# Decoder layer with attention, Mamba scan and ternary-weight feed-forward block

A Trainium2 kernel in Tile, and a series of changes to it. Each change is traced through the code, then its result is given.

The kernel projects values, then queries and keys, computes softmax and splat attention for sixteen groups of four heads, and ends with a feed-forward block per batch. Two generators, `mam` and `quant`, are advanced by `follow()` after each pair of value tiles and at the yields of the main streams, so Mamba steps and weight quantisation are interleaved with the projections and the attention. TensorE fills PSUM tiles under the tags `s`, `av`, `den` and `m`; ScalarE and VectorE read them, GpSimd adds elementwise work, and DMAs carry stages through DRAM tiles such as `qst`, `vd`, `accd` and `guq`. The framework orders accesses to each tile by the order in which the code writes them and hands a slot on only after every access to its previous tile.

## The inputs

The reference program's inputs, by name, type and shape:

~~~text
x: float32 [4, 512, 512]
ctx_1024: float32 [4, 512, 256]
L0_attn_Wq: float32 [512, 512]
L0_attn_Wk: float32 [512, 512]
L0_attn_Wv: float32 [512, 512]
L0_attn_Wo: float32 [512, 512]
L0_attn_splat_positions: float32 [16, 8, 32]
L0_attn_splat_directions: float32 [16, 8, 32]
L0_attn_splat_log_scales: float32 [16, 8]
L0_attn_splat_log_amplitudes: float32 [16, 8]
L0_attn_directional_strength: float32 []
L0_attn_gsa_strength: float32 []
L0_xattn_in_proj_w: float32 [512, 256]
L0_xattn_conv_w: float32 [512, 4]
L0_xattn_conv_b: float32 [512]
L0_xattn_x_proj_w: float32 [48, 512]
L0_xattn_dt_proj_w: float32 [512, 16]
L0_xattn_dt_proj_b: float32 [512]
L0_xattn_A_log: float32 [512, 16]
L0_xattn_D: float32 [512]
L0_ffn_w_gate_up: float32 [4096, 512]
L0_ffn_w_proj: float32 [512, 2048]
~~~

## The kernel

This version passes the check below.

~~~python
import math
from contextlib import ExitStack
import numpy as np
import concourse.bass as bass
import concourse.tile as tile
from concourse import mybir
from concourse.masks import make_identity
from concourse._compat import with_exitstack
F32 = mybir.dt.float32
F32R = mybir.dt.float32r
BF16 = mybir.dt.bfloat16
F16 = mybir.dt.float16
I16 = mybir.dt.int16
AF = mybir.ActivationFunctionType
ALU = mybir.AluOpType
AX = mybir.AxisListType
PSUM = bass.MemoryType.PSUM
DRAM = bass.MemoryType.DRAM
B, S, HID = 4, 512, 512
NH, NS, D = 16, 8, 32
DM, DI, NST, DTR = 256, 512, 16, 16
FH = 2048
P = 128
XS = 2048.0
LN_EPS = 1e-5
RMS_EPS = float(np.finfo(np.float32).eps)
SM = 1.0 / math.sqrt(D)
def _shape_constants():
    r = np.arange(P)
    rc, rj = r // 32, (r // 8) % 4
    m4 = (rj[:, None] == np.arange(4)[None, :]).astype(np.float32)
    selc = np.zeros((P, 4, P), np.float32)
    for c in range(4):
        for j in range(4):
            selc[32 * j + c, c, 32 * j : 32 * j + 32] = 1.0
    dmap = np.zeros((P, P), np.float32)
    dmap[r, 32 * rj + rc] = 1.0
    onesel = np.zeros((P, 4, 32), np.float32)
    for c in range(4):
        onesel[:, c, c] = 1.0
    onesel[:, 0, 4:] = 1.0
    onesbd = (r[:, None] // 32 == np.arange(32)[None, :] // 8).astype(np.float32)
    return np.ascontiguousarray(
        np.concatenate(
            [m4, selc.reshape(P, -1), dmap, dmap.T, onesel.reshape(P, -1), onesbd], axis=1
        )
    )
def bc(ap, shape):
    return ap.to_broadcast(shape)
@with_exitstack
def tile_decoder_layer(
    ctx: ExitStack,
    tc: tile.TileContext,
    x: bass.AP,
    xT: bass.AP,
    ctxT: bass.AP,
    wq: bass.AP,
    wk: bass.AP,
    wv: bass.AP,
    wo: bass.AP,
    pos: bass.AP,
    dirs: bass.AP,
    lsc: bass.AP,
    lam: bass.AP,
    dstr: bass.AP,
    gstr: bass.AP,
    inpT: bass.AP,
    cw: bass.AP,
    cb: bass.AP,
    xpT: bass.AP,
    dtT: bass.AP,
    dtb: bass.AP,
    alog: bass.AP,
    dskip: bass.AP,
    wguT: bass.AP,
    wpT: bass.AP,
    cst: bass.AP,
    out: bass.AP,
):
    nc = tc.nc
    const = ctx.enter_context(tc.tile_pool(name="const", bufs=1))
    dram = ctx.enter_context(tc.tile_pool(name="dram", bufs=1, space=DRAM))
    mpool = ctx.enter_context(tc.tile_pool(name="mam", bufs=1))
    mps = ctx.enter_context(tc.tile_pool(name="mps", bufs=1, space=PSUM))
    ident = const.tile([P, P], F32, name="ident")
    make_identity(nc, ident)
    cs = const.tile([P, cst.shape[1]], F32, name="cs")
    nc.sync.dma_start(cs, cst)
    o = 0
    m4 = cs[:, o : o + 4]
    o += 4
    selc0 = cs[:, o : o + 512]
    o += 512
    dmap = cs[:, o : o + P]
    o += P
    sel20 = cs[:, o : o + P]
    o += P
    onesel = cs[:, o : o + P].rearrange("p (c m) -> p c m", c=4)
    o += P
    onesbd = cs[:, o : o + 32]
    ones1 = const.tile([P, 1], F32, name="ones1")
    nc.vector.memset(ones1, 1.0)
    neghalf = const.tile([P, 4], F32, name="neghalf")
    nc.vector.memset(neghalf, -0.5)
    poshalf = const.tile([P, 2], F32, name="poshalf")
    nc.vector.memset(poshalf, 0.5)
    a_sb = const.tile([P, 4, NST], F32, name="a_sb")
    cw_sb = const.tile([P, 4, 4], F32, name="cw_sb")
    cb_sb = const.tile([P, 4], F32, name="cb_sb")
    dtb_sb = const.tile([P, 4], F32, name="dtb_sb")
    dsk_sb = const.tile([P, 4], F32, name="dsk_sb")
    xp_sb = const.tile([P, 4, 48], F32, name="xp_sb")
    dt_sb = const.tile([DTR, DI], F32, name="dt_sb")
    inp_sb = const.tile([P, 2, DI], F32, name="inp_sb")
    nc.sync.dma_start(inp_sb, inpT.rearrange("(k p) e -> p k e", p=P))
    nc.sync.dma_start(cw_sb, cw.rearrange("(k p) t -> p k t", p=P))
    nc.sync.dma_start(cb_sb, cb.rearrange("(k p) o -> p (k o)", p=P))
    nc.sync.dma_start(xp_sb, xpT.rearrange("(k p) m -> p k m", p=P))
    nc.sync.dma_start(dt_sb, dtT)
    nc.sync.dma_start(dtb_sb, dtb.rearrange("(k p) o -> p (k o)", p=P))
    nc.sync.dma_start(dsk_sb, dskip.rearrange("(k p) o -> p (k o)", p=P))
    nc.sync.dma_start(a_sb, alog.rearrange("(k p) n -> p k n", p=P))
    nc.scalar.activation(a_sb, a_sb, AF.Exp)
    nc.vector.tensor_scalar(a_sb, a_sb, -1.0, None, ALU.mult)
    da = [const.tile([P, 2, S], F32, name=f"da{i}") for i in range(3)]
    for t in da:
        nc.gpsimd.memset(t[:, :, 0:1], 0.0)
    qst = [[dram.tile([4, 96, S], F32, name=f"qst{b}_{c}") for c in range(4)] for b in range(B)]
    kst = [[dram.tile([4, 96, S], F32, name=f"kst{b}_{c}") for c in range(4)] for b in range(B)]
    vd = [dram.tile([4, P, HID], F32, name=f"vd{b}") for b in range(B)]
    xdd = [dram.tile([48, S], F32, name=f"xdd{b}") for b in range(B)]
    accd = [dram.tile([4, P, S], F32, name=f"accd{b}") for b in range(B)]
    x1d = [dram.tile([4, P, HID], F32, name=f"x1d{b}") for b in range(B)]
    x2d = [dram.tile([4, P, HID], F32, name=f"x2d{b}") for b in range(B)]
    guq = [[dram.tile([P, 1024], BF16, name=f"guq{k}_{f}") for f in range(4)] for k in range(4)]
    wpq = [dram.tile([P, 2, 512], BF16, name=f"wpq{f}") for f in range(8)]
    mst = {}
    def mamba_prep(b):
        ct = mpool.tile([P, 2, S], F32, tag="ct", name=f"ct{b}")
        nc.sync.dma_start(ct, ctxT[b].rearrange("(k p) l -> p k l", p=P))
        u = mpool.tile([P, 4, S], F32, tag="u", name=f"u{b}")
        for eb in range(4):
            ps = mps.tile([P, S], F32, tag="m", name=f"xin{b}_{eb}")
            for k in range(2):
                nc.tensor.matmul(
                    ps, inp_sb[:, k, eb * P : (eb + 1) * P], ct[:, k, :], start=(k == 0), stop=(k == 1)
                )
            ue = u[:, eb, :]
            nc.scalar.activation(
                ue, ps, AF.Identity, bias=cb_sb[:, eb : eb + 1], scale=cw_sb[:, eb, 3:4]
            )
            for t in (2, 1, 0):
                sh = 3 - t
                nc.vector.scalar_tensor_tensor(
                    ue[:, sh:], ps[:, : S - sh], cw_sb[:, eb, t : t + 1], ue[:, sh:], ALU.mult, ALU.add
                )
            yield 2.0
        nc.scalar.activation(u, u, AF.Silu)
        xps = mps.tile([48, S], F32, tag="m", name=f"xps{b}")
        for eb in range(4):
            nc.tensor.matmul(xps, xp_sb[:, eb, :], u[:, eb, :], start=(eb == 0), stop=(eb == 3))
        xd = mpool.tile([48, S], F32, tag="xd", name=f"xd{b}")
        nc.scalar.copy(xd, xps)
        nc.sync.dma_start(xdd[b], xd)
        yield 2.0
        delta = mpool.tile([P, 4, S], F32, tag="delta", name=f"delta{b}")
        du = mpool.tile([P, 4, S], F32, tag="du", name=f"du{b}")
        ai = mpool.tile([P, 4, S], F32, tag="dbu", bufs=3, name=f"ai{b}")
        for eb in range(4):
            nc.scalar.activation(ai[:, eb, :], u[:, eb, :], AF.Copy, scale=dsk_sb[:, eb : eb + 1])
        nc.sync.dma_start(accd[b].rearrange("k p l -> p k l"), ai)
        es, ms = [], []
        for eb in range(4):
            ps = mps.tile([P, S], F32, tag="m", name=f"dps{b}_{eb}")
            nc.tensor.matmul(ps, dt_sb[:, eb * P : (eb + 1) * P], xd[0:DTR, :], start=True, stop=True)
            e = mpool.tile([P, S], F32, tag="e", bufs=2, name=f"e{b}_{eb}")
            m = mpool.tile([P, S], F32, tag="mx", bufs=2, name=f"m{b}_{eb}")
            db = dtb_sb[:, eb : eb + 1]
            nc.scalar.activation(e, ps, AF.Abs, bias=db)
            nc.vector.tensor_scalar(m, ps, db, 0.0, ALU.add, ALU.max)
            nc.scalar.activation(e, e, AF.Exp, scale=-1.0)
            de = delta[:, eb, :]
            nc.vector.tensor_scalar(de, e, 1.0, None, ALU.add)
            nc.vector.scalar_tensor_tensor(e, de, 1.0, e, ALU.subtract, ALU.subtract)
            nc.gpsimd.tensor_tensor(m, m, e, ALU.subtract)
            es.append(e)
            ms.append(m)
            nc.scalar.activation(de, de, AF.Ln)
            nc.gpsimd.tensor_tensor(de, de, m, ALU.add)
            nc.vector.tensor_tensor(du[:, eb, :], de, u[:, eb, :], ALU.mult)
            yield 2.0
        mst[b] = (delta, du)
    def mamba_step(b, n):
        delta, du = mst[b]
        bct = mpool.tile([P, 2, S], F32, tag="bc", bufs=2, name=f"bc{b}_{n}")
        nc.sync.dma_start(
            bct, bc(xdd[b][DTR + n : 48 : NST, :].unsqueeze(0), [P, 2, S])
        )
        h = mpool.tile([P, 4, S], F32, tag="dbu", bufs=3, name=f"h{b}_{n}")
        nc.gpsimd.tensor_tensor(h, du, bc(bct[:, 0:1, :], [P, 4, S]), ALU.mult)
        for hf in range(2):
            dat = da[(2 * (16 * b + n) + hf) % 3]
            for i in range(2):
                eb = 2 * hf + i
                nc.scalar.activation(
                    dat[:, i, 1:], delta[:, eb, 1:], AF.Exp, scale=a_sb[:, eb, n : n + 1]
                )
            hh = h[:, 2 * hf : 2 * hf + 2, :].rearrange("p k l -> p (k l)")
            nc.vector.tensor_tensor_scan(
                hh, dat.rearrange("p k l -> p (k l)"), hh, 0.0, ALU.mult, ALU.add
            )
        nc.vector.tensor_tensor(h, h, bc(bct[:, 1:2, :], [P, 4, S]), ALU.mult)
        nc.gpsimd.dma_start(accd[b].rearrange("k p l -> p k l"), h, accum_op=ALU.add)
    def mamba_stream():
        for b in range(B):
            yield from mamba_prep(b)
            for n in range(NST):
                mamba_step(b, n)
                yield 7.0
            mdone.add(b)
    mdone = set()
    def quant_tile(qp, psf, src, dst, key):
        w = qp.tile([P, 1024], BF16, tag="qw", bufs=1, name=f"qw{key}")
        w3 = w if len(src.shape) == 2 else w.rearrange("p (a b) -> p a b", a=src.shape[1])
        nc.gpsimd.dma_start(w3, src)
        a = qp.tile([P, 1024], BF16, tag="qa", name=f"qa{key}")
        nc.vector.tensor_scalar(a.bitcast(I16), w.bitcast(I16), 0x7FFF, None, ALU.bitwise_and)
        ps = psf(f"qps{key}")
        for i in range(2):
            nc.tensor.matmul(
                ps[:, i, :], bones, a[:, i * 512 : (i + 1) * 512], start=True, stop=True
            )
        s = qp.tile([P, 1024], BF16, tag="qs", name=f"qs{key}")
        nc.scalar.copy(s.rearrange("p (a b) -> p a b", a=2), ps)
        nc.vector.tensor_scalar(s, s, 1e-8, None, ALU.max)
        m = qp.tile([P, 1024], BF16, tag="qm", name=f"qm{key}")
        nc.vector.tensor_scalar(m, a, 2.0, None, ALU.mult)
        nc.vector.tensor_tensor(m, m, s, ALU.is_gt)
        nc.vector.tensor_tensor(s, s, a, ALU.subtract)
        nc.vector.tensor_tensor(a, a, s, ALU.add)
        nc.vector.tensor_tensor(a, a, m, ALU.mult)
        nc.vector.tensor_scalar(w.bitcast(I16), w.bitcast(I16), -0x8000, None, ALU.bitwise_and)
        nc.vector.tensor_tensor(w.bitcast(I16), w.bitcast(I16), a.bitcast(I16), ALU.bitwise_or)
        nc.sync.dma_start(dst, w3)
    bones = const.tile([P, P], BF16, name="bones")
    nc.vector.memset(bones, 0.0)
    nc.vector.memset(bones[0:64, 0:64], 1.0 / 64)
    nc.vector.memset(bones[64:128, 64:128], 1.0 / 64)
    def quant_stream(qp, psf):
        for f in range(4):
            for k in range(4):
                quant_tile(
                    qp, psf, wguT[k * P : (k + 1) * P, f * 1024 : (f + 1) * 1024], guq[k][f], f"g{k}_{f}"
                )
                yield 1.0
        for f in range(8):
            quant_tile(
                qp, psf, wpT[f * 256 : (f + 1) * 256, :].rearrange("(a p) d -> p a d", p=P), wpq[f], f"p{f}"
            )
            yield 1.0
    class Stream:
        def __init__(self, gen, total):
            self.gen, self.total, self.at, self.live = gen, total, 0.0, True
        def step(self):
            try:
                self.at += next(self.gen)
            except StopIteration:
                self.live = False
                self.at = self.total
        def advance(self, frac):
            while self.live and self.at < frac * self.total:
                self.step()
        def finish(self):
            while self.live:
                self.step()
    mam = Stream(mamba_stream(), 4 * (14 + 16 * 7.0))
    actx = ExitStack()
    apool = actx.enter_context(tc.tile_pool(name="attk", bufs=1))
    qan = [apool.tile([P, S], F32, name=f"qan{b}") for b in range(B)]
    kvm = [apool.tile([P, P], F32, name=f"kvm{b}") for b in range(B)]
    selc = apool.tile([P, 4, P], F32, name="selc")
    sel2 = apool.tile([P, P], F32, name="sel2")
    qpool = actx.enter_context(tc.tile_pool(name="qnt", bufs=1))
    aps = actx.enter_context(tc.tile_pool(name="aps", bufs=1, space=PSUM))
    def ps_s(name):
        return aps.tile([P, 2, 512], F32, tag="s", bufs=2, name=name)
    def ps_a(name, shape=(P, 512)):
        return aps.tile(list(shape), F32, tag="av", bufs=2, name=name)
    def ps_d(name, shape=(P, 512)):
        return aps.tile(list(shape), F32, tag="den", bufs=1, name=name)
    quant = Stream(quant_stream(qpool, ps_s), 24.0)
    def split_weight(pool, nm, w_):
        hi = pool.tile([P, 4, HID], F32R, name=f"w{nm}hi")
        lo = pool.tile([P, 4, HID], F32R, name=f"w{nm}lo")
        for k in range(4):
            raw = pool.tile([P, HID], F32, tag="raw", bufs=2, name=f"w{nm}raw{k}")
            nc.sync.dma_start(raw, w_[k * P : (k + 1) * P, :])
            nc.scalar.copy(hi[:, k, :], raw)
            nc.vector.tensor_tensor(lo[:, k, :], raw, hi[:, k, :].bitcast(F32), ALU.subtract)
        return hi, lo
    def split_x(pool, b, key):
        xhi = pool.tile([P, 4, S], F32R, tag="xhi", name=f"xhi{key}{b}")
        xlo = pool.tile([P, 4, S], F32R, tag="xlo", name=f"xlo{key}{b}")
        for k in range(4):
            raw = pool.tile([P, S], F32, tag="raw", bufs=2, name=f"xraw{key}{b}_{k}")
            nc.sync.dma_start(raw, xT[k * P : (k + 1) * P, b * S : (b + 1) * S])
            nc.scalar.copy(xhi[:, k, :], raw)
            nc.vector.tensor_tensor(xlo[:, k, :], raw, xhi[:, k, :].bitcast(F32), ALU.subtract)
        return xhi, xlo
    def mm3(ps, whi, wlo, xhi, xlo, first, last):
        nc.tensor.matmul(ps, whi, xhi, start=first, stop=False)
        nc.tensor.matmul(ps, whi, xlo, start=False, stop=False)
        nc.tensor.matmul(ps, wlo, xhi, start=False, stop=last)
    p_at = 0.0
    P_TOTAL = 4 * 38 + 4 * 80 + 4 * 85.0
    def follow():
        mam.advance(max(0.0, (p_at + 30.0) / (P_TOTAL - 60.0)))
        quant.advance(min(1.0, p_at / 380.0))
    with tc.tile_pool(name="vproj", bufs=1) as vp:
        vhi, vlo = split_weight(vp, "v", wv)
        for b in range(B):
            xhi, xlo = split_x(vp, b, "v")
            for tp_ in range(2):
                ps = ps_s(f"vps{b}_{tp_}")
                for i in range(2):
                    tt = slice((2 * tp_ + i) * P, (2 * tp_ + i + 1) * P)
                    for k in range(4):
                        mm3(ps[:, i, :], xhi[:, k, tt], xlo[:, k, tt], vhi[:, k, :], vlo[:, k, :], k == 0, k == 3)
                v32 = vp.tile([P, 2, HID], F32, tag="v32", bufs=2, name=f"v32_{b}_{tp_}")
                nc.scalar.copy(v32, ps)
                nc.sync.dma_start(vd[b][2 * tp_ : 2 * tp_ + 2].rearrange("t p h -> p t h"), v32)
                p_at += 5.2
                follow()
    with tc.tile_pool(name="qkv", bufs=1) as qk:
        pn = qk.tile([P, D], F32, name="pn")
        dn = qk.tile([P, D], F32, name="dn")
        nc.sync.dma_start(pn, pos)
        nc.sync.dma_start(dn, dirs)
        sq2 = qk.tile([P, 2], F32, name="sq2")
        t32 = qk.tile([P, D], F32, name="t32")
        for i, v_ in enumerate((pn, dn)):
            nc.vector.tensor_tensor(t32, v_, v_, ALU.mult)
            nc.vector.tensor_reduce(sq2[:, i : i + 1], t32, AX.X, ALU.add)
        nc.gpsimd.tensor_tensor(sq2, sq2, poshalf, ALU.pow)
        nc.vector.tensor_scalar(sq2, sq2, 1e-12, None, ALU.add)
        nc.vector.reciprocal(sq2, sq2)
        nc.vector.tensor_scalar(pn, pn, sq2[:, 0:1], math.sqrt(D) * 0.3, ALU.mult, ALU.mult)
        nc.vector.tensor_scalar(dn, dn, sq2[:, 1:2], None, ALU.mult)
        p2 = qk.tile([P, 1], F32, name="p2")
        npd = qk.tile([P, 1], F32, name="npd")
        nc.vector.tensor_tensor(t32, pn, pn, ALU.mult)
        nc.vector.tensor_reduce(p2, t32, AX.X, ALU.add)
        nc.vector.tensor_tensor(t32, pn, dn, ALU.mult)
        nc.vector.tensor_reduce(npd, t32, AX.X, ALU.add)
        nc.vector.tensor_scalar(npd, npd, -1.0, None, ALU.mult)
        nc.vector.tensor_scalar(pn, pn, -2.0, None, ALU.mult)
        pmT = qk.tile([P, P], F32, name="pmT")
        dmT = qk.tile([P, P], F32, name="dmT")
        ex = qk.tile([P, 4, D], F32, name="ex")
        for v_, dst in ((pn, pmT), (dn, dmT)):
            nc.vector.tensor_tensor(
                ex, bc(m4.unsqueeze(2), [P, 4, D]), bc(v_.unsqueeze(1), [P, 4, D]), ALU.mult
            )
            pst = ps_a("exps", (P, P))
            nc.tensor.transpose(pst, ex.rearrange("p a b -> p (a b)"), ident)
            nc.vector.tensor_copy(dst, pst)
        nis = qk.tile([P, 1], F32, name="nis")
        nc.sync.dma_start(nis, lsc)
        nc.scalar.activation(nis, nis, AF.Exp)
        nc.vector.tensor_scalar(nis, nis, 0.3, 1.2, ALU.max, ALU.min)
        nc.vector.tensor_tensor(nis, nis, nis, ALU.mult)
        nc.vector.reciprocal(nis, nis)
        nc.vector.tensor_scalar(nis, nis, -0.5, None, ALU.mult)
        la = qk.tile([NH, NS], F32, name="la")
        nc.sync.dma_start(la, lam)
        lm = qk.tile([NH, 1], F32, name="lm")
        nc.vector.tensor_reduce(lm, la, AX.X, ALU.max)
        nc.vector.tensor_scalar(la, la, lm, None, ALU.subtract)
        nc.scalar.activation(la, la, AF.Exp)
        nc.vector.tensor_reduce(lm, la, AX.X, ALU.add)
        nc.vector.reciprocal(lm, lm)
        nc.vector.tensor_scalar(la, la, lm, None, ALU.mult)
        lad = dram.tile([P, 1], F32, name="lad")
        nc.sync.dma_start(lad.rearrange("(h n) o -> h (n o)", h=NH), la)
        amp = qk.tile([P, 1], F32, name="amp")
        nc.sync.dma_start(amp, lad)
        sg = qk.tile([P, 2], F32, name="sg")
        nc.sync.dma_start(sg[:, 0:1], bc(dstr, [P, 1]))
        nc.sync.dma_start(sg[:, 1:2], bc(gstr, [P, 1]))
        nc.scalar.activation(sg, sg, AF.Exp, scale=-1.0)
        nc.vector.tensor_scalar(sg, sg, 1.0, None, ALU.add)
        nc.vector.reciprocal(sg, sg)
        dsc = sg[:, 0:1]
        blend = qk.tile([P, 2], F32, name="blend")
        nc.vector.tensor_scalar(blend[:, 0:1], sg[:, 1:2], 0.1, 0.05, ALU.mult, ALU.min)
        nc.vector.tensor_scalar(blend[:, 1:2], blend[:, 0:1], -1.0, 1.0, ALU.mult, ALU.add)
        nc.vector.tensor_scalar(sel2, sel20, blend[:, 0:1], None, ALU.mult)
        nc.vector.tensor_scalar(
            selc.rearrange("p a b -> p (a b)"), selc0, blend[:, 1:2], None, ALU.mult
        )
        s1k = qk.tile([P, 1], F32, name="s1k")
        s1q = qk.tile([P, 1], F32, name="s1q")
        s2q = qk.tile([P, 1], F32, name="s2q")
        nc.vector.tensor_scalar(s1k, dsc, -1.0, 1.0, ALU.mult, ALU.add)
        nc.vector.tensor_tensor(s1q, s1k, amp, ALU.mult)
        nc.vector.tensor_tensor(s2q, dsc, amp, ALU.mult)
        whl = {nm: split_weight(qk, nm, w_) for nm, w_ in (("q", wq), ("k", wk))}
        def affinity(b, nm, q32, sq, s1, s2):
            tp = ps_a(f"tp{nm}{b}")
            pj = ps_a(f"pj{nm}{b}")
            for c in range(4):
                r = slice(32 * c, 32 * c + 32)
                nc.tensor.matmul(tp[r, :], pmT[:, r], q32[:, c, :], start=True, stop=False, skip_group_check=True)
            for c in range(4):
                r = slice(32 * c, 32 * c + 32)
                nc.tensor.matmul(tp[r, :], onesbd, sq[:, c, :], start=False, stop=True, skip_group_check=True)
            for c in range(4):
                r = slice(32 * c, 32 * c + 32)
                nc.tensor.matmul(pj[r, :], dmT[:, r], q32[:, c, :], start=True, stop=True, skip_group_check=True)
            d2 = qk.tile([P, S], F32, tag="d2", name=f"d2{nm}{b}")
            pp = qk.tile([P, S], F32, tag="pp", name=f"pp{nm}{b}")
            nc.scalar.activation(d2, tp, AF.Relu, bias=p2)
            nc.scalar.activation(pp, pj, AF.Square, bias=npd)
            nc.vector.tensor_tensor(pp, d2, pp, ALU.subtract)
            nc.vector.tensor_scalar(pp, pp, 0.0, None, ALU.max)
            nc.scalar.activation(d2, d2, AF.Exp, scale=nis)
            nc.scalar.activation(pp, pp, AF.Exp, scale=nis)
            nc.vector.tensor_scalar(d2, d2, s1, None, ALU.mult)
            dst = qan[b] if nm == "q" else qk.tile([P, S], F32, tag="ka", name=f"ka{b}")
            nc.vector.scalar_tensor_tensor(dst, pp, s2, d2, ALU.mult, ALU.add)
            return dst
        def qkv_stream():
            for b in range(B):
                xhi, xlo = split_x(qk, b, "q")
                yield 0.5
                ka = None
                for nm in ("q", "k"):
                    whi, wlo = whl[nm]
                    q32 = qk.tile([P, 4, S], F32, tag="q32", name=f"{nm}32_{b}")
                    sq = qk.tile([P, 4, S], F32, tag="sq", name=f"{nm}sq_{b}")
                    st = qst[b] if nm == "q" else kst[b]
                    for cp in range(2):
                        ps = ps_s(f"{nm}ps{b}_{cp}")
                        for i in range(2):
                            c = 2 * cp + i
                            cc = slice(c * P, (c + 1) * P)
                            for k in range(4):
                                mm3(ps[:, i, :], whi[:, k, cc], wlo[:, k, cc], xhi[:, k, :], xlo[:, k, :], k == 0, k == 3)
                        c2 = slice(2 * cp, 2 * cp + 2)
                        nc.scalar.copy(q32[:, c2, :], ps)
                        nc.gpsimd.tensor_tensor(sq[:, c2, :], q32[:, c2, :], q32[:, c2, :], ALU.mult)
                        for i in range(2):
                            hi = qk.tile([P, S], F32R, tag="hi", bufs=3, name=f"{nm}hi{b}_{cp}_{i}")
                            lo = qk.tile([P, S], F32R, tag="lo", bufs=3, name=f"{nm}lo{b}_{cp}_{i}")
                            nc.scalar.copy(hi, ps[:, i, :])
                            nc.vector.tensor_tensor(lo, ps[:, i, :], hi.bitcast(F32), ALU.subtract)
                            d_ = st[2 * cp + i]
                            pieces = (hi, lo, hi) if nm == "q" else (hi, hi, lo)
                            for r, pc in enumerate(pieces):
                                nc.sync.dma_start(d_[:, 32 * r : 32 * r + 32, :], pc.bitcast(F32))
                        yield 5.2
                    if nm == "q":
                        affinity(b, "q", q32, sq, s1q, s2q)
                    else:
                        ka = affinity(b, "k", q32, sq, s1k, dsc)
                    yield 3.0
                ksum = qk.tile([P, 1], F32, tag="ksum", name=f"ksum{b}")
                nc.vector.tensor_reduce(ksum, ka, AX.X, ALU.add)
                kt_ps = ps_a(f"ktps{b}")
                for t in range(4):
                    nc.tensor.transpose(kt_ps[:, t * P : (t + 1) * P], ka[:, t * P : (t + 1) * P], ident)
                kaT = qk.tile([P, 4, P], F32, tag="kaT", name=f"kaT{b}")
                nc.scalar.copy(kaT.rearrange("p a b -> p (a b)"), kt_ps)
                kv = ps_d(f"kv{b}", (P, P))
                for t in range(4):
                    v32 = qk.tile([P, HID], F32, tag="raw", bufs=2, name=f"vre{b}_{t}")
                    nc.sync.dma_start(v32, vd[b][t])
                    for c in range(4):
                        r = slice(32 * c, 32 * c + 32)
                        nc.tensor.matmul(
                            kv[r, :], kaT[:, t, r], v32[:, c * P : (c + 1) * P],
                            start=(t == 0), stop=(t == 3), skip_group_check=True,
                        )
                nc.vector.tensor_tensor(
                    kvm[b].rearrange("p (a d) -> p a d", a=4),
                    kv.rearrange("p (a d) -> p a d", a=4),
                    bc(m4.unsqueeze(2), [P, 4, D]),
                    ALU.mult,
                )
                kd = qk.tile([P, P], F32, tag="kd", name=f"kd{b}")
                nc.vector.tensor_scalar(kd, dmap, ksum, None, ALU.mult)
                dps = ps_a(f"den2_{b}")
                nc.tensor.matmul(dps, kd, qan[b], start=True, stop=True)
                r2 = qk.tile([P, S], F32, tag="d2", name=f"r2_{b}")
                nc.vector.tensor_scalar(r2, dps, 1e-8, None, ALU.add)
                nc.vector.reciprocal(r2, r2)
                rps = ps_a(f"r2ps{b}")
                nc.tensor.matmul(rps, sel2, r2, start=True, stop=True)
                nc.vector.tensor_tensor(qan[b], qan[b], rps, ALU.mult)
                yield 2.0
        for cst_ in qkv_stream():
            p_at += cst_
            follow()
    with tc.tile_pool(name="att", bufs=1) as at:
        wo_sb = at.tile([P, 4, HID], F32, name="wo_sb")
        nc.sync.dma_start(wo_sb, wo.rearrange("(k p) h -> p k h", p=P))
        QS = [at.tile([97, 4, S], F32R, name=f"QS{i}") for i in range(2)]
        KS = [at.tile([97, 4, S], F32R, name=f"KS{i}") for i in range(2)]
        one_f = at.tile([97, S], F32, name="one_f")
        nc.vector.memset(one_f[96:97, :], 1.0)
        for t in KS:
            for h in range(4):
                nc.scalar.copy(t[96:97, h, :], one_f[96:97, :])
        vts = {}
        dens = {}
        avs = {}
        def load_group(g):
            b, c = divmod(g, 4)
            nc.gpsimd.dma_start(QS[g % 2][0:96], qst[b][c].rearrange("h r f -> r h f"))
            nc.gpsimd.dma_start(KS[g % 2][0:96], kst[b][c].rearrange("h r f -> r h f"))
            vt = at.tile([P, 4, P], F32, tag="vt", bufs=2, name=f"vt{g}")
            nc.sync.dma_start(vt, vd[b][:, :, c * P : (c + 1) * P].rearrange("t p h -> p t h"))
            vts[g] = vt
        def score_head(g, h, mx):
            q_, k_ = QS[g % 2], KS[g % 2]
            for hf in range(2):
                ps = ps_s(f"sc{g}_{h}_{hf}")
                for i in range(2):
                    qb = 2 * hf + i
                    nc.tensor.matmul(
                        ps[:, i, :], q_[0:96, h, qb * P : (qb + 1) * P], k_[0:96, h, :], start=True, stop=True
                    )
                nc.vector.tensor_reduce(mx[:, 4 * h + 2 * hf : 4 * h + 2 * hf + 2], ps, AX.X, ALU.max)
        def max_row(g, mx):
            mps_ = ps_a(f"mxT{g}", (16, P))
            nc.tensor.transpose(mps_, mx, ident)
            mrow = at.tile([16, P], F32R, tag="mrow", bufs=2, name=f"mrow{g}")
            nc.scalar.activation(mrow, mps_, AF.Copy, scale=-1.0)
            nc.gpsimd.dma_start(
                QS[g % 2][96:97].rearrange("o h f -> o (h f)"), mrow
            )
        def unit_scores(g, kb):
            pt = at.tile([P, 4, S], F32, tag="pt", bufs=2, name=f"pt{g}_{kb}")
            for hp in range(2):
                ps = ps_s(f"st{g}_{kb}_{hp}")
                for i in range(2):
                    h = 2 * hp + i
                    nc.tensor.matmul(
                        ps[:, i, :], KS[g % 2][:, h, kb * P : (kb + 1) * P], QS[g % 2][:, h, :], start=True, stop=True
                    )
                nc.scalar.activation(pt[:, 2 * hp : 2 * hp + 2, :], ps, AF.Exp, scale=SM)
            return pt
        def unit_values(g, kb, pt):
            b, c = divmod(g, 4)
            if kb == 0:
                avs[g] = ps_a(f"av{g}")
                if c == 0:
                    dens[b] = ps_d(f"den{b}")
            for h in range(4):
                r = slice(32 * h, 32 * h + 32)
                nc.tensor.matmul(
                    avs[g][r, :], vts[g][:, kb, r], pt[:, h, :], start=(kb == 0), stop=(kb == 3), skip_group_check=True
                )
            for h in range(4):
                r = slice(32 * h, 32 * h + 32)
                nc.tensor.matmul(
                    dens[b][r, :], onesel[:, c, :], pt[:, h, :],
                    start=(kb == 0 and c == 0), stop=(kb == 3 and c == 3), skip_group_check=True,
                )
        def att_stream():
            load_group(0)
            mx = at.tile([P, 16], F32, tag="mx", bufs=2, name="mx0")
            for h in range(4):
                score_head(0, h, mx)
            max_row(0, mx)
            yield 4.0
            load_group(1)
            ao = None
            for g in range(16):
                b, c = divmod(g, 4)
                if c == 0:
                    ao = at.tile([P, 4, S], F32, tag="ao", name=f"ao{b}")
                nx = g + 1 < 16
                if nx:
                    mx = at.tile([P, 16], F32, tag="mx", bufs=2, name=f"mx{g + 1}")
                prev = None
                for kb in range(4):
                    pt = unit_scores(g, kb)
                    if prev is not None:
                        unit_values(g, *prev)
                    prev = (kb, pt)
                    if nx and kb < 2:
                        score_head(g + 1, 2 * kb, mx)
                        score_head(g + 1, 2 * kb + 1, mx)
                    if nx and kb == 2:
                        max_row(g + 1, mx)
                    yield 3.8
                unit_values(g, *prev)
                if g + 2 < 16:
                    load_group(g + 2)
                nc.scalar.copy(ao[:, c, :], avs[g])
                if c == 3:
                    yield from att_out(b, ao)
        def att_out(b, ao):
            r1 = at.tile([P, S], F32, tag="r1", name=f"r1_{b}")
            nc.vector.reciprocal(r1, dens[b])
            for c in range(4):
                rp = ps_a(f"rp{b}_{c}")
                nc.tensor.matmul(rp, selc[:, c, :], r1, start=True, stop=True)
                nc.vector.tensor_tensor(ao[:, c, :], ao[:, c, :], rp, ALU.mult)
                np_ = ps_a(f"gs{b}_{c}")
                nc.tensor.matmul(
                    np_, kvm[b][32 * c : 32 * c + 32, :], qan[b][32 * c : 32 * c + 32, :], start=True, stop=True
                )
                nc.vector.tensor_tensor(ao[:, c, :], ao[:, c, :], np_, ALU.add)
            yield 7.0
            for t in range(4):
                wps = ps_a(f"wo{b}_{t}")
                for c in range(4):
                    nc.tensor.matmul(
                        wps, ao[:, c, t * P : (t + 1) * P], wo_sb[:, c, :], start=(c == 0), stop=(c == 3)
                    )
                xr = at.tile([P, HID], F32, tag="xr", bufs=2, name=f"xr{b}_{t}")
                nc.sync.dma_start(xr, x[b * S + t * P : b * S + (t + 1) * P, :])
                nc.vector.tensor_tensor(xr, xr, wps, ALU.add)
                layer_norm(at, xr, xr, f"1_{b}_{t}")
                nc.sync.dma_start(x1d[b][t], xr)
                yield 3.5
        def layer_norm(pool, dst, src, key):
            st = pool.tile([P, 6], F32, tag="lnst", bufs=2, name=f"lnst{key}")
            mv = pool.tile([P, 2], F32, tag="lnmv", bufs=2, name=f"lnmv{key}")
            rs = pool.tile([P, 1], F32, tag="lnrs", bufs=2, name=f"lnrs{key}")
            nc.vector.bn_stats(st, src)
            nc.vector.bn_aggr(mv, st)
            nc.vector.tensor_scalar(rs, mv[:, 1:2], LN_EPS, None, ALU.add)
            nc.gpsimd.tensor_tensor(rs, rs, neghalf[:, 0:1], ALU.pow)
            nc.vector.tensor_scalar(dst, src, mv[:, 0:1], rs, ALU.subtract, ALU.mult)
        for cst_ in att_stream():
            p_at += cst_
            follow()
        quant.finish()
    actx.close()
    fp = ctx.enter_context(tc.tile_pool(name="ffn", bufs=1))
    fps = ctx.enter_context(tc.tile_pool(name="fps", bufs=1, space=PSUM))
    def ps_f(name, shape=(P, 512)):
        return fps.tile(list(shape), F32, tag="f", bufs=3, name=name)
    wgu = fp.tile([P, 4, 2 * FH], BF16, name="wgu")
    for f in range(4):
        for k in range(4):
            nc.sync.dma_start(wgu[:, k, f * 1024 : (f + 1) * 1024], guq[k][f])
    x2t = {}
    def pre_stream(b):
        yg = fp.tile([P, 4, S], F32, tag="yg", name=f"yg{b}")
        nc.sync.dma_start(yg, accd[b].rearrange("k p l -> p k l"))
        for eb in range(4):
            z = fp.tile([P, S], F32, tag="z", bufs=2, name=f"z{b}_{eb}")
            nc.sync.dma_start(z, x1d[b][eb])
            nc.scalar.activation(z, z, AF.Silu)
            nc.gpsimd.tensor_tensor(yg[:, eb, :], yg[:, eb, :], z, ALU.mult)
        yield
        hi = fp.tile([P, 4, S], F16, tag="x2hi", bufs=2, name=f"x2hi{b}")
        lo = fp.tile([P, 4, S], F16, tag="x2lo", bufs=2, name=f"x2lo{b}")
        for lb in range(4):
            ll = slice(lb * P, (lb + 1) * P)
            ps = ps_f(f"yT{b}_{lb}")
            for eb in range(4):
                nc.tensor.transpose(ps[:, eb * P : (eb + 1) * P], yg[:, eb, ll], ident)
            x2 = fp.tile([P, HID], F32, tag="x2", bufs=2, name=f"x2_{b}_{lb}")
            nc.sync.dma_start(x2, x1d[b][lb])
            nc.vector.tensor_tensor(x2, x2, ps, ALU.add)
            layer_norm(fp, x2, x2, f"2_{b}_{lb}")
            nc.sync.dma_start(x2d[b][lb], x2)
            yield
            pt = ps_f(f"x2T{b}_{lb}")
            for k in range(4):
                nc.tensor.transpose(pt[:, k * P : (k + 1) * P], x2[:, k * P : (k + 1) * P], ident)
            pv = pt.rearrange("p (k l) -> p k l", k=4)
            nc.scalar.activation(hi[:, :, ll], pv, AF.Copy, scale=XS)
            nc.vector.scalar_tensor_tensor(lo[:, :, ll], pv, XS, hi[:, :, ll], ALU.mult, ALU.subtract)
            yield
        x2t[b] = (hi, lo)
    def ffn_stream(b):
        hi, lo = x2t[b]
        acc = [fps.tile([P, HID], F32, tag="acc", bufs=4, name=f"acc{b}_{t}") for t in range(4)]
        h2 = fp.tile([P, S], F32, tag="h2", name=f"h2_{b}")
        wpt = None
        def proj(j, hh, hl, wp_):
            for t in range(4):
                tt = slice(t * P, (t + 1) * P)
                nc.tensor.matmul(acc[t], hh[:, tt], wp_, start=(j == 0), stop=False)
                nc.tensor.matmul(acc[t], hl[:, tt], wp_, start=False, stop=(j == 15))
        pend = None
        for j in range(16):
            if j % 2 == 0:
                wpt = fp.tile([P, 2, HID], F32R, tag="wp", bufs=3, name=f"wp{b}_{j}")
                nc.gpsimd.dma_start(wpt, wpq[j // 2])
            gps, ups = ps_f(f"g{b}_{j}"), ps_f(f"u{b}_{j}")
            for ps, c0 in ((gps, j * P), (ups, FH + j * P)):
                for k in range(4):
                    w_ = wgu[:, k, c0 : c0 + P]
                    nc.tensor.matmul(ps, w_, hi[:, k, :], start=(k == 0), stop=False)
                    nc.tensor.matmul(ps, w_, lo[:, k, :], start=False, stop=(k == 3))
            if pend is not None:
                proj(*pend)
            h = fp.tile([P, S], F32, tag="h", bufs=2, name=f"h{b}_{j}")
            hh = fp.tile([P, S], F32R, tag="hh", bufs=2, name=f"hh{b}_{j}")
            hl = fp.tile([P, S], F32R, tag="hl", bufs=2, name=f"hl{b}_{j}")
            nc.scalar.activation(h, gps, AF.Silu, scale=1.0 / XS)
            nc.vector.tensor_tensor(h, h, ups, ALU.mult)
            nc.scalar.copy(hh, h)
            nc.vector.tensor_tensor(hl, h, hh.bitcast(F32), ALU.subtract)
            if j == 0:
                nc.scalar.activation(h2, h, AF.Square, scale=1.0 / XS)
            else:
                nc.scalar.activation(h, h, AF.Square, scale=1.0 / XS)
                nc.gpsimd.tensor_tensor(h2, h2, h, ALU.add)
            pend = (j, hh, hl, wpt[:, j % 2, :])
            yield 5.2
        proj(*pend)
        ss = ps_f(f"ss{b}", (P, 4))
        for t in range(4):
            nc.tensor.matmul(ss[:, t : t + 1], h2[:, t * P : (t + 1) * P], ones1, start=True, stop=True)
        inv = fp.tile([P, 4], F32, tag="inv", bufs=2, name=f"inv{b}")
        nc.vector.tensor_scalar(inv, ss, 1.0 / FH, RMS_EPS, ALU.mult, ALU.add)
        nc.gpsimd.tensor_tensor(inv, inv, neghalf, ALU.pow)
        nc.vector.tensor_scalar(inv, inv, 1.0 / XS, None, ALU.mult)
        for t in range(4):
            y = fp.tile([P, HID], F32, tag="y", bufs=2, name=f"y{b}_{t}")
            nc.sync.dma_start(y, x2d[b][t])
            nc.vector.scalar_tensor_tensor(y, acc[t], inv[:, t : t + 1], y, ALU.mult, ALU.add)
            layer_norm(fp, y, y, f"3_{b}_{t}")
            nc.sync.dma_start(out[b * S + t * P : b * S + (t + 1) * P, :], y)
        yield 2.0
    def need(b):
        while b not in mdone:
            mam.step()
    need(0)
    for _ in pre_stream(0):
        pass
    for b in range(B):
        pre = None
        for i, cst_ in enumerate(ffn_stream(b)):
            p_at += cst_
            mam.advance(max(0.0, (p_at + 30.0) / (P_TOTAL - 60.0)))
            if b + 1 < B:
                if i == 5:
                    need(b + 1)
                    pre = pre_stream(b + 1)
                if pre is not None:
                    next(pre, None)
        if pre is not None:
            for _ in pre:
                pass
    mam.finish()
_LAYOUT = {
    "x": lambda i: i["x"].reshape(B * S, HID),
    "xT": lambda i: i["x"].reshape(B * S, HID).T,
    "ctxT": lambda i: i["ctx_1024"].transpose(0, 2, 1),
    "wq": lambda i: i["L0_attn_Wq"],
    "wk": lambda i: i["L0_attn_Wk"],
    "wv": lambda i: i["L0_attn_Wv"],
    "wo": lambda i: i["L0_attn_Wo"],
    "pos": lambda i: i["L0_attn_splat_positions"].reshape(P, D),
    "dirs": lambda i: i["L0_attn_splat_directions"].reshape(P, D),
    "lsc": lambda i: i["L0_attn_splat_log_scales"].reshape(P, 1),
    "lam": lambda i: i["L0_attn_splat_log_amplitudes"],
    "dstr": lambda i: i["L0_attn_directional_strength"].reshape(1, 1),
    "gstr": lambda i: i["L0_attn_gsa_strength"].reshape(1, 1),
    "inpT": lambda i: i["L0_xattn_in_proj_w"].T,
    "cw": lambda i: i["L0_xattn_conv_w"],
    "cb": lambda i: i["L0_xattn_conv_b"].reshape(DI, 1),
    "xpT": lambda i: i["L0_xattn_x_proj_w"].T,
    "dtT": lambda i: i["L0_xattn_dt_proj_w"].T,
    "dtb": lambda i: i["L0_xattn_dt_proj_b"].reshape(DI, 1),
    "alog": lambda i: i["L0_xattn_A_log"],
    "dskip": lambda i: i["L0_xattn_D"].reshape(DI, 1),
    "wguT": lambda i: i["L0_ffn_w_gate_up"].T,
    "wpT": lambda i: i["L0_ffn_w_proj"].T,
    "cst": lambda i: _shape_constants(),
}
def kernel(**inputs):
    import concourse.bacc as _bacc
    from concourse.bass_utils import run_bass_kernel_spmd as _run
    raw = {k: np.asarray(v) for k, v in inputs.items()}
    nc = _bacc.Bacc("TRN2", target_bir_lowering=False, num_devices=1)
    arrays, args = {}, []
    for name, lay in _LAYOUT.items():
        a = np.ascontiguousarray(lay(raw))
        arrays[f"in_{name}_dram"] = a
        args.append(
            nc.dram_tensor(f"in_{name}_dram", a.shape, mybir.dt.from_np(a.dtype), kind="ExternalInput").ap()
        )
    args.append(nc.dram_tensor("out_0_dram", (B * S, HID), F32, kind="ExternalOutput").ap())
    with tile.TileContext(nc) as tc:
        tile_decoder_layer(tc, *args)
    r = _run(nc, [arrays], core_ids=[0])
    return r.results[0]["out_0_dram"].reshape(B, S, HID)
~~~

## The check

Each version is built for the chip and then run in the instruction-level simulator with its race detector on. The run must end, and the outputs must be finite and agree with the reference within bounds. A version can fail by a data race (a PSUM bank conflict among them), a semaphore race, a deadlock, NaN or inf, wrong values, a read of memory that it has not written, or a refusal by the build. The simulator fills memory that was never written with NaN and refuses most reads of bytes that still belong to an earlier tile. Tile gives a tile its slot at its first write; tiles of one tag take their slots in the order in which the code first writes them, while other ready work may be reordered; a deadlock over slots is found when the kernel is built.

## Change 1, to the kernel above

~~~diff
--- before.py
+++ after.py
@@ -589,13 +589,12 @@
                     if prev is not None:
                         unit_values(g, *prev)
                     prev = (kb, pt)
-                    if nx and kb < 2:
-                        score_head(g + 1, 2 * kb, mx)
-                        score_head(g + 1, 2 * kb + 1, mx)
-                    if nx and kb == 2:
-                        max_row(g + 1, mx)
+                    if nx:
+                        score_head(g + 1, kb, mx)
                     yield 3.8
                 unit_values(g, *prev)
+                if nx:
+                    max_row(g + 1, mx)
                 if g + 2 < 16:
                     load_group(g + 2)
                 nc.scalar.copy(ao[:, c, :], avs[g])
~~~

The change runs one `score_head(g + 1, kb, mx)` per `kb` instead of two in the first two iterations, and moves `max_row(g + 1, mx)` behind the last `unit_values` of group `g`. Two things are to be checked: whether all sixteen columns of `mx` and row 96 of `QS` are written before their readers, and whether the `mxT` tile gets an `av` slot while `avs[g]` is still unread.

`score_head(g + 1, kb, mx)` fills columns `4 * h` to `4 * h + 3` of `mx`, so `kb` = 0 to 3 gives columns 0-3, 4-7, 8-11 and 12-15. All four calls stand before `max_row(g + 1, mx)`, whose transpose reads the sixteen columns. Its DMA writes row 96 of `QS[(g + 1) % 2]` after the reads by `unit_scores(g - 1, kb)` and before `unit_scores(g + 1, 0)` reads all 97 rows. `load_group(g + 2)` then fills the other buffer, `QS[g % 2]`, after the four `unit_scores(g, kb)`. Every reader finds its data written.

Tag `av` has two slots, and the first writes still run `avs[g]`, then `mxT{g + 1}`. While `avs[g]` holds one slot, the other last held a tile written before it, such as `mxT{g}`, or `wo{b - 1}_3` when `c == 0` and `g` is above 0. The readers of these, the `mrow` activation or the add into `xr`, and the copy of an earlier `avs` tile into `ao`, are traced before `avs[g]` and need no later `av` tile. `mxT{g + 1}` therefore gets that slot, and `nc.scalar.copy(ao[:, c, :], avs[g])` still reads an intact tile.

Verdict: it passes the check.

Result: the version passed the check.

## Change 2, to the kernel above

~~~diff
--- before.py
+++ after.py
@@ -537,7 +537,7 @@
             mrow = at.tile([16, P], F32R, tag="mrow", bufs=2, name=f"mrow{g}")
             nc.scalar.activation(mrow, mps_, AF.Copy, scale=-1.0)
             nc.gpsimd.dma_start(
-                QS[g % 2][96:97].rearrange("o h f -> o (h f)"), mrow
+                QS[g % 2][96:97].rearrange("o h (q p) -> (o h q) p", p=P), mrow
             )
         def unit_scores(g, kb):
             pt = at.tile([P, 4, S], F32, tag="pt", bufs=2, name=f"pt{g}_{kb}")
~~~

The change rewrites the destination view of the DMA in `max_row` from one row of 2048 elements to sixteen rows of 128 elements. Two things are to be checked: whether the view `(o h q) p` of `QS[g % 2][96:97]` still addresses partition 96 alone, and whether its row order matches the partitions of `mrow`, which follow the columns `4 * h + qb` of `mx`.

`QS[i]` is `at.tile([97, 4, S], F32R, name=f"QS{i}")`, so one partition holds 4 × 512 = 2048 elements. In the slice `[96:97]`, `o` has count 1 and `h` steps 512. Splitting the last axis with `p=P` gives `q` four steps of 128, and since 4 × 128 = 512, `(o h q)` merges into sixteen entries with step 128. That axis becomes dim 0, and its count equals the sixteen partitions of `mrow`.

The Trainium skill's page "DMA: Bandwidth & Descriptors" says that an SBUF-side pattern gets its partition from dim 0 only. Dim 0 thus asks for sixteen partitions spaced 128 elements, while neighbouring partitions of this tensor are 2048 apart. All sixteen blocks lie inside partition 96, and dim 0 cannot walk within a row.

The order itself is right: partition `4 * h + qb` of `mrow` meets row `4 * h + q` of the view. That does not make the destination pattern expressible, so the build cannot compile this DMA.

Verdict: the build refuses it.

Result: the version was refused by the build.

~~~text
ValueError: I-2312: neuron-cc cannot compile the DMA traced at kernel.py:539. Its destination access pattern on QS0_2257 is [[128, 16], [1, 128]] ([step, count] in elements, after Bass reshaped it to match the other side), starting at element 196608. Dim 0 has a step of 128, but dim 0 on SB visits partitions, which are 2048 elements apart in this tensor. To stay inside one partition, make that partition dim 0 with a count of 1 and put the steps in later dims, for example tile[p : p + 1, :].rearrange("o (a b) -> o a b", b=...). To visit several partitions, step a multiple of 2048 elements, or issue one DMA for each step of dim 0.
  line 796, in kernel: r = _run(nc, [arrays], core_ids=[0])
~~~

## Change 3, on top of change 1

~~~diff
--- before.py
+++ after.py
@@ -220,7 +220,7 @@
             mdone.add(b)
     mdone = set()
     def quant_tile(qp, psf, src, dst, key):
-        w = qp.tile([P, 1024], BF16, tag="qw", bufs=1, name=f"qw{key}")
+        w = qp.tile([P, 1024], BF16, tag="qw", bufs=2, name=f"qw{key}")
         w3 = w if len(src.shape) == 2 else w.rearrange("p (a b) -> p a b", a=src.shape[1])
         nc.gpsimd.dma_start(w3, src)
         a = qp.tile([P, 1024], BF16, tag="qa", name=f"qa{key}")
~~~

The change gives the tag `qw` in `quant_tile` two buffers instead of one, on top of the respread `score_head` calls. Two things are to be checked: whether the pools open beside `qkv` still fit in SBUF with another 2 KiB per partition in `qnt`, and whether each `w` slot is reused only after `nc.sync.dma_start(dst, w3)` has read it.

Rounding each tile up to 32 bytes per partition, `const` takes 24,224 bytes, `mam` 71,680, `attk` 12,800 and `qkv` 92,960. `qnt` has `qw` at 2 × 2,048 plus `qa`, `qs` and `qm` at 2,048 each, which is 10,240. The sum is 211,904. The Trainium skill's page "SBUF — State Buffer" leaves 224 − 16, about 208 KiB, or about 212,800 bytes, so about 900 remain.

Of the 24 quantised tiles, tile `t` takes the `qw` slot of an earlier tile, that of `t - 2` while `t - 1` still holds the other. Its first write, `nc.gpsimd.dma_start(w3, src)`, waits until every access to that earlier tile has completed, and the last of these is `nc.sync.dma_start(dst, w3)`. The two DMAs sit on different queues; the slot's release orders them.

The single slots of `qa`, `qs` and `qm` make tile `t` wait for tile `t - 1`, traced earlier. On tag `s`, `follow()` runs at yields or after the copy into `v32`, where the readers of earlier `s` tiles, such as the reduces of `score_head` and the `Exp` of `unit_scores`, are already traced. All waits point backwards.

Verdict: it passes the check.

Result: the version passed the check.

## Change 4, to the kernel above

~~~diff
--- before.py
+++ after.py
@@ -498,6 +498,11 @@
                 nc.tensor.matmul(rps, sel2, r2, start=True, stop=True)
                 nc.vector.tensor_tensor(qan[b], qan[b], rps, ALU.mult)
                 yield 2.0
+        p_at = 0.0
+        P_TOTAL = 4 * 38 + 4 * 80 + 4 * 85.0
+        def follow():
+            mam.advance(max(0.0, (p_at + 30.0) / (P_TOTAL - 60.0)))
+            quant.advance(min(1.0, p_at / 380.0))
         for cst_ in qkv_stream():
             p_at += cst_
             follow()
~~~

The change sets `p_at` back to zero and defines `P_TOTAL` and `follow` again just before the `qkv_stream` loop. Two things are to be checked: whether `quant.finish()` and `need` still place every write of `guq`, `wpq` and `accd` ahead of its reads, and whether the shifted interleaving of `mam` and `quant` leaves an order of first writes, such as on tag `s`, without deadlock.

`quant.finish()` follows the `att_stream` loop, and the `wgu` loads from `guq` and the `wpt` loads from `wpq` come after it. It runs `quant` to its end whatever `p_at` holds. `p_at` now reaches 117.2 after `qkv_stream` and 448.4 after `att_stream`, past 380, so all 24 tiles are already traced there. `need(b)` steps `mam` until `mdone.add(b)` has run, which follows the sixteen `mamba_step(b, n)`. It stands before each `pre_stream(b)`, so every accumulation into `accd[b]` precedes the load of `yg`.

After `vproj`, `mam.at` is 53 and `quant.at` is 3. `advance` never steps back: it pauses until `p_at` passes about 49.1 and 47.5 and then goes on. Within `qkv_stream` and `att_stream`, steps still fall only at yields. There each earlier `s` tile has its readers traced: the copies and subtract in `qkv_stream`, the reduce or `Exp` in `att_stream`. A `qps` tile is read by `nc.scalar.copy` inside `quant_tile` itself. `mam` allocates from its own `mpool` and `mps`. Slot waits therefore point only at earlier code under the shifted interleaving.

Verdict: it passes the check.

Result: the version passed the check.
